# A change to a kernel

A Trainium2 kernel in Tile for eight cores. Each change is traced through the code before it is run; then its result is given, and at the end why.

## The kernel

This version passes the check below.

~~~python
import concourse.bass as bass
from concourse import mybir
from concourse.masks import make_identity
BF = mybir.dt.bfloat16
F32 = mybir.dt.float32
I32 = mybir.dt.int32
AF = mybir.ActivationFunctionType
OP = mybir.AluOpType
CORES = ("core_a", "core_b", "hbm")
EPS = 1e-5
NT = 8
NG = 4
E, F = 8, 512
def input_shard_spec():
    return {"L0_attn_x": (CORES, None, None)}
def kernel(tc, ins, outs):
    nc = tc.nc
    with tc.sbuf_pool(name="sb", bufs=1) as sb, tc.psum_pool(name="ps", bufs=1) as ps:
        with tc.manual_schedule():
            body(tc, nc, ins, outs, sb, ps)
def body(tc, nc, ins, outs, sb, ps):
    V, S, G, P = nc.vector, nc.scalar, nc.gpsimd, nc.tensor
    out = outs[0]
    def tile(shape, dt, name):
        return sb.tile(shape, dt, name=name)
    def pproj(name, shape=(128, 2, 256), dt=F32):
        return ps.tile(list(shape), dt, name=name, tag="proj", bufs=4)
    x_sb = tile([128, 2, 128], BF, "x_sb")
    pk1 = tile([8, 128], BF, "pk1")
    pk2 = tile([2, 128], BF, "pk2")
    bias = tile([128, 1024], BF, "bias")
    wr = tile([8, 128], BF, "wr")
    bvb = tile([128, 1024], BF, "bvb")
    bob = tile([128, 128], BF, "bob")
    wT = {n: tile([128, 1, 1024], BF, n + "T") for n in ("WQ", "WK", "WV", "Wg")}
    woT = tile([128, 8, 128], BF, "woT")
    w1T = tile([128, 1, E * F], BF, "w1T")
    w2T = tile([128, 4, E * 128], BF, "w2T")
    def row(n):
        return ins[n].rearrange("(o c) -> o c", o=1)
    nc.sync.dma_start(out=x_sb[:], in_=ins["L0_attn_x"][0].rearrange("(j p) d -> p j d", p=128))
    nc.scalar.preload_act_table_set("natural_log_exp_and_others")
    nc.scalar.dma_start(out=pk1[:], in_=ins["L0_attn_alpha_logit"].rearrange("h i -> (h i)").rearrange("(n p) -> n p", p=128))
    nc.scalar.dma_start(out=pk2[0:1, :], in_=row("L0_attn_ln_gamma"))
    nc.scalar.dma_start(out=pk2[1:2, :], in_=row("L0_attn_ln_beta"))
    for n in ("WQ", "WK", "WV", "Wg"):
        nc.sync.dma_start_transpose(out=wT[n][:], in_=ins["L0_attn_" + n][:, :])
        if n == "WK":
            nc.sync.dma_start(out=bvb[:], in_=row("L0_attn_bV").to_broadcast([128, 1024]))
    nc.sync.dma_start(out=bob[:], in_=row("L0_attn_bO").to_broadcast([128, 128]))
    nc.sync.dma_start(out=wr[:], in_=ins["L0_ffn_Wr"][:, :])
    nc.sync.dma_start_transpose(out=woT[:], in_=ins["L0_attn_WO"][:, :])
    nc.sync.dma_start_transpose(out=w1T[:], in_=ins["L0_ffn_W1"].rearrange("e f d -> (e f) d"))
    nc.sync.dma_start_transpose(out=w2T[:], in_=ins["L0_ffn_W2"].rearrange("e d f -> (e d) f"))
    def causal(a, pattern):
        G.affine_select(out=a, in_=a, pattern=pattern, compare_op=OP.is_ge, fill=0.0, base=0, channel_multiplier=-1)
    def zero(eng, ap):
        eng.memset(ap.bitcast(F32), 0.0)
    KS = [tile([128, 4, 4, 2, 64], BF, f"KS{i}") for i in range(2)]
    KL = tile([128, NT, 2, 64], BF, "KL")
    warm = tile([128, 512], BF, "warm")
    zero(V, bias[:])
    zero(V, warm[:])
    vb = tile([128, 1], F32, "vb")
    V.memset(vb[:], EPS * EPS)
    mhalf = tile([128, 2], F32, "mhalf")
    V.memset(mhalf[:], -0.5)
    zero(V, KS[0][:].rearrange("p a j q s -> p (a j q s)"))
    ident = tile([128, 128], BF, "ident")
    make_identity(nc, ident[:])
    G.dma_start(out=bias[0:1, :], in_=row("L0_attn_bQ"))
    G.dma_start(out=bias[64:65, :], in_=row("L0_attn_bK"))
    G.dma_start(out=bias[32:33, :], in_=row("L0_attn_bg"))
    iot = tile([128, 73], F32, "iot")
    io8 = tile([128, 8], F32, "io8")
    G.iota(iot[:], pattern=[[-1, 73]], base=8, channel_multiplier=0, allow_small_or_imprecise_dtypes=True)
    zero(G, KS[1][:].rearrange("p a j q s -> p (a j q s)"))
    mask = tile([128, 128], BF, "mask")
    G.memset(mask[:], 1.0)
    causal(mask[:], [[1, 128]])
    def stile(name):
        return ps.tile([128, 512], F32, name=name, tag="S", bufs=4)
    wps = stile("wps")
    def keep_warm(n):
        for i in range(n):
            P.matmul(wps[:], warm[:, 0:128], warm[:], start=True, stop=True)
    keep_warm(3)
    st = tile([128, 2, 6], F32, "st")
    mv = tile([128, 2, 2], F32, "mv")
    lnv = tile([128, 2], F32, "lnv")
    rr = tile([128, 2, 2], F32, "rr")
    xn = tile([128, 2, 128], BF, "xn")
    gbf = tile([128, 2], F32, "gbf")
    lgf = tile([128, 8], F32, "lgf")
    nla = tile([128, 8], F32, "nla")
    xnT = tile([128, 256], BF, "xnT")
    wrT = tile([128, 8], BF, "wrT")
    arg = tile([128, NT, 73], F32, "arg")
    Et = tile([128, NT, 74], BF, "Et")
    Ft = tile([128, NT, 72], BF, "Ft")
    def args(eng, lo, hi):
        n = hi - lo
        eng.tensor_tensor(out=arg[:, lo:hi], in0=nla[:, lo:hi].unsqueeze(2).to_broadcast([128, n, 73]),
                          in1=iot[:].unsqueeze(1).to_broadcast([128, n, 73]), op=OP.mult)
    def exps(lo, hi):
        S.activation(Et[:, lo:hi, 0:73], arg[:, lo:hi], AF.Exp)
    def flip(eng, lo, hi):
        eng.tensor_copy(Ft[:, lo:hi, :], Et[:, lo:hi, 1:73][:, :, ::-1])
    sc = tile([128, 2, 2], F32, "sc")
    v1 = tile([128, 2], F32, "v1")
    def rstd(j):
        S.activation(lnv[:, j:j + 1], mv[:, j, 1:2], AF.Ln, scale=1.0 + EPS, bias=vb[:])
        S.activation(rr[:, 0, j:j + 1], lnv[:, j:j + 1], AF.Exp, scale=-0.5)
    pT = ps.tile([128, 256], BF, name="pT", tag="S", bufs=4)
    def normal(j):
        V.tensor_scalar(out=xn[:, j, :], in0=x_sb[:, j, :], scalar1=mv[:, j, 0:1], scalar2=rr[:, 0, j:j + 1],
                        op0=OP.subtract, op1=OP.mult)
        P.transpose(pT[:, j * 128:(j + 1) * 128], xn[:, j, :], ident[:])
    def affine(j):
        c = slice(j * 128, (j + 1) * 128)
        V.tensor_scalar(out=xnT[:, c], in0=pT[:, c], scalar1=gbf[:, 0:1], scalar2=gbf[:, 1:2], op0=OP.mult, op1=OP.add)
    for j in range(2):
        V.bn_stats(out=st[:, j, :], in_=x_sb[:, j, :])
        V.bn_aggr(out=mv[:, j, :], in_=st[:, j, :])
    V.tensor_scalar(out=v1[:], in0=mv[:, :, 1], scalar1=EPS, scalar2=None, op0=OP.add)
    rstd(0)
    pk1T = pproj("pk1T", (128, 8), BF)
    P.transpose(pk1T[:], pk1[:], ident[0:8, 0:8])
    keep_warm(2)
    V.tensor_scalar_max(lgf[:], pk1T[:], -9.7)
    S.activation(nla[:], lgf[:], AF.Exp, scale=-1.0)
    S.activation(nla[:], nla[:], AF.Ln, bias=1.0)
    pk2T = pproj("pk2T", (128, 2), BF)
    P.transpose(pk2T[:], pk2[:], ident[0:2, 0:2])
    normal(0)
    args(V, 0, 4)
    V.tensor_copy(gbf[:], pk2T[:])
    args(G, 4, 8)
    G.tensor_tensor(out=rr[:, 1, :], in0=v1[:], in1=mhalf[:], op=OP.pow)
    rstd(1)
    exps(0, 4)
    exps(4, 8)
    base = tile([128, 2, 128], F32, "base")
    xl = tile([128, 2, 128], F32, "xl")
    Qr = tile([128, NT, 256], BF, "Qr")
    Kr = tile([128, NT, 256], BF, "Kr")
    Gt = tile([128, NT, 256], BF, "Gt")
    Vt = tile([128, 2, 1024], BF, "Vt")
    QA = tile([128, NT, 128], BF, "QA")
    KA = tile([128, NT, 128], BF, "KA")
    QD = tile([128, NT, 256], BF, "QD")
    QL = tile([128, NT, 2, 64], BF, "QL")
    OG = tile([128, NT, 256], BF, "OG")
    AA = tile([128, 3, 2, NT, 128], BF, "AA")
    zero(G, AA[:, 0, 1, 4:8, :])
    x1 = tile([128, 2, 128], F32, "x1")
    def residual():
        for j in range(2):
            G.tensor_scalar(out=xl[:, j, :], in0=x_sb[:, j, :], scalar1=sc[:, 0, j:j + 1], scalar2=sc[:, 1, j:j + 1],
                            op0=OP.mult, op1=OP.add)
    def residual2():
        G.tensor_tensor(out=base[:], in0=xl[:], in1=bob[:].unsqueeze(1).to_broadcast([128, 2, 128]), op=OP.add)
    def tl(c):
        return slice(4 * c, 4 * c + 4)
    def tk(b):
        return slice(128 * b, 128 * b + 128)
    def copy(eng, dst, src):
        (S.copy if eng is S else V.tensor_copy)(dst, src)
    def bmm(o, rows, i, k, start):
        P.matmul(o, bias[rows, k * 128:(k + 1) * 128], ident[rows, i:i + 1].to_broadcast([rows.stop - rows.start, 128]),
                 start=start, stop=False, skip_group_check=True)
    def wmm(o, n, k, b):
        P.matmul(o, wT[n][:, 0, k * 128:(k + 1) * 128], xnT[:, tk(b)], start=False, stop=True, skip_group_check=True)
    ROW = {"WQ": 0, "Wg": 32, "WK": 64}
    def biases(c, *names):
        t = {n: pproj("p", (128, 4, 128)) for n in names}
        for u in range(4):
            for n in names:
                i = ROW[n]
                bmm(t[n][:, u, :], slice(0, 128) if len(names) == 1 else slice(i, i + 32), i, 4 * c + u, u == 0)
        return t
    def project(n, b, c, t=None):
        t = (t or biases(c, n))[n]
        for u in range(4):
            wmm(t[:, u, :], n, 4 * c + u, b)
        return t
    def qproj(b, c, t=None):
        t = project("WQ", b, c, t)
        return lambda eng=S: copy(eng, Qr[:, tl(c), tk(b)], t[:])
    def kproj(b, c, t=None):
        t = project("WK", b, c, t)
        return lambda eng=S: copy(eng, Kr[:, tl(c), tk(b)], t[:])
    def gproj(b, c, t=None):
        t = project("Wg", b, c, t)
        return lambda: S.activation(Gt[:, tl(c), tk(b)], t[:], AF.Silu)
    def vproj(b, c):
        pv = pproj("pv", (128, 512))
        o = slice(512 * c, 512 * c + 512)
        P.matmul(pv[:], xnT[:, tk(b)], wT["WV"][:, 0, o], start=True, stop=True)
        return lambda: V.tensor_tensor(out=Vt[:, b, o], in0=pv[:], in1=bvb[:, o], op=OP.add)
    def tab(t, c, lo, n, blocks=None):
        v = t[:, tl(c), lo:lo + n]
        return v if blocks is None else v.unsqueeze(2).to_broadcast([128, 4, blocks, n])
    def decayD(b, c):
        a = tl(c)
        V.tensor_tensor(out=QD[:, a, tk(b)].rearrange("p a (b t) -> p a b t", t=16),
                        in0=Qr[:, a, tk(b)].rearrange("p a (b t) -> p a b t", t=16), in1=tab(Et, c, 0, 16, 8), op=OP.mult)
    def decayS(b, c, js=range(4)):
        a, i = tl(c), (2 * b + c) % 2
        k = Kr[:, a, tk(b)].rearrange("p a (h t) -> p a h t", h=2)
        for j in js:
            n = 16 * (j + 1)
            V.tensor_tensor(out=KS[i][:, :, j, :, 0:n], in0=k[:, :, :, 0:n], in1=tab(Ft, c, 56 - 16 * j, n, 2), op=OP.mult)
    def decayQL(eng, b, c):
        a = tl(c)
        eng.tensor_tensor(out=QL[:, a, b], in0=Qr[:, a, 128 * b + 64:128 * b + 128], in1=tab(Et, c, 8, 64), op=OP.mult)
    def decayKL(eng, b, c):
        a = tl(c)
        eng.tensor_tensor(out=KL[:, a, b], in0=Kr[:, a, 128 * b:128 * b + 64], in1=tab(Ft, c, 0, 64), op=OP.mult)
    def decayK0(c):
        a = tl(c)
        G.tensor_tensor(out=KA[:, a, 64:128], in0=Kr[:, a, 64:128], in1=tab(Ft, c, 0, 64), op=OP.mult)
    def decayK1(c):
        a = tl(c)
        G.tensor_tensor(out=KA[:, a, 0:64], in0=KL[:, a, 0], in1=Et[:, a, 72:73].to_broadcast([128, 4, 64]), op=OP.mult)
    def decayQ0(c):
        a = tl(c)
        G.tensor_tensor(out=QA[:, a, 0:64], in0=Qr[:, a, 128:192], in1=tab(Et, c, 8, 64), op=OP.mult)
    def decayQ1(c):
        a = tl(c)
        G.tensor_tensor(out=QA[:, a, 64:128], in0=QL[:, a, 1], in1=Et[:, a, 72:73].to_broadcast([128, 4, 64]), op=OP.mult)
    def half(A, h):
        return A[h][:].rearrange("p (u t) -> p u t", u=4)
    def evac_act(A, i, c, h):
        S.copy(AA[:, i, h, tl(c), :], half(A, h))
    def evac_dve(A, i, c, h):
        V.copy_predicated(AA[:, i, h, tl(c), :], mask[:].bitcast(mybir.dt.uint16).unsqueeze(1).to_broadcast([128, 4, 128]), half(A, h))
    def diag(b, c, h):
        causal(AA[:, b, h, tl(c), :], [[0, 4], [1, 128]])
    def scores(b, c, warmup=0):
        A = [stile("A") for _ in range(2)]
        for _ in range(warmup):
            P.matmul(A[0][:], warm[:, 0:128], warm[:], start=True, stop=True, skip_group_check=True)
        i = (2 * b + c) % 2
        QDb = QD[:, :, tk(b)].rearrange("p a (q j t) -> p a j q t", q=2, j=4)
        for u in range(4):
            for j in range(4):
                for hh in range(2):
                    r = slice(64 * hh, 64 * hh + 64)
                    o = A[hh][:, u * 128:u * 128 + 128].rearrange("p (q j t) -> p j q t", q=2, j=4)
                    P.matmul(o[:, j], KS[i][r, u, j].rearrange("p q s -> p (q s)"), QDb[r, 4 * c + u, j], start=True, stop=True, skip_group_check=True)
        for u in range(4):
            for hh in range(2):
                r = slice(64 * hh, 64 * hh + 64)
                P.matmul(A[hh][0:64, u * 128 + 64:u * 128 + 128], KL[r, 4 * c + u, b, :], QL[r, 4 * c + u, b, :], start=True, stop=True, skip_group_check=True)
        return A
    def cross(c):
        A = [pproj("X", (128, 512)) for _ in range(2)]
        for u in range(4):
            for hh in range(2):
                r = slice(64 * hh, 64 * hh + 64)
                P.matmul(A[hh][:, u * 128:u * 128 + 128], KA[r, 4 * c + u, :], QA[r, 4 * c + u, :], start=True, stop=True, skip_group_check=True)
        return [lambda eng, h=h: copy(eng, AA[:, 2, h, tl(c), :], A[h][:].rearrange("p (u t) -> p u t", u=4)) for h in range(2)]
    def av(b, c):
        O = (stile("O") if b == 0 else pproj("O", (128, 512)))[:].rearrange("p (u t) -> p u t", u=4)
        for u in range(4):
            p = 4 * c + u
            for s in range(b, -1, -1):
                for hh in range(2):
                    h = 2 * p + hh
                    P.matmul(O[64 * hh:64 * hh + 64, u, :], Vt[:, s, 64 * h:64 * h + 64], AA[:, 2 if s < b else b, hh, p, :],
                             start=s == b, stop=s == 0, skip_group_check=True)
        return lambda: V.tensor_tensor(out=OG[:, tl(c), tk(b)], in0=O, in1=Gt[:, tl(c), tk(b)], op=OP.mult)
    st2 = tile([128, 2, 6], F32, "st2")
    mv2 = tile([128, 2, 2], F32, "mv2")
    ve = tile([128, 2], F32, "ve")
    r2 = tile([128, 2], F32, "r2")
    xn2 = tile([128, 2, 128], BF, "xn2")
    x2T = tile([128, 256], BF, "x2T")
    lgt = tile([128, 2, 8], F32, "lgt")
    m8 = tile([128, 2, 8], F32, "m8")
    i8 = tile([128, 2, 8], mybir.dt.uint32, "i8")
    i8f = tile([128, 2, 8], F32, "i8f")
    w12 = tile([128, 2, 2], F32, "w12")
    dl = tile([128, 2], F32, "dl")
    gate = tile([128, 2, 8], F32, "gate")
    g2 = tile([128, 2, 8], F32, "g2")
    hT = tile([128, 2, E, 4, 128], BF, "hT")
    mine = tile([128, 2, 128], BF, "mine")
    xo = tile([128, 2, 128], F32, "xo")
    def wo(j):
        y = pproj("y", (128, 128))
        for p in range(NT):
            P.matmul(y[:], OG[:, p, j * 128:(j + 1) * 128], woT[:, p, :], start=p == 0, stop=p == NT - 1)
        def power():
            V.tensor_scalar(out=ve[:, j:j + 1], in0=mv2[:, j, 1:2], scalar1=EPS, scalar2=None, op0=OP.add)
            G.tensor_tensor(out=r2[:, j:j + 1], in0=ve[:, j:j + 1], in1=mhalf[:, 0:1], op=OP.pow)
        return (lambda: V.tensor_tensor(out=x1[:, j, :], in0=y[:], in1=base[:, j, :], op=OP.add),
                lambda: V.bn_stats(out=st2[:, j, :], in_=x1[:, j, :]),
                lambda: V.bn_aggr(out=mv2[:, j, :], in_=st2[:, j, :]),
                power)
    def ln2(j):
        V.tensor_scalar(out=xn2[:, j, :], in0=x1[:, j, :], scalar1=mv2[:, j, 0:1], scalar2=r2[:, j:j + 1],
                        op0=OP.subtract, op1=OP.mult)
    def ln2t(j):
        pT = pproj("pT2", (128, 128), BF)
        P.transpose(pT[:], xn2[:, j, :], ident[:])
        V.tensor_copy(x2T[:, j * 128:(j + 1) * 128], pT[:])
    def router(j):
        pl = pproj("pl", (128, 8))
        P.matmul(pl[:], x2T[:, j * 128:(j + 1) * 128], wrT[:], start=True, stop=True)
        V.max(out=m8[:, j, :], in_=pl[:])
        V.max_index(out=i8[:, j, :], in_max=m8[:, j, :], in_values=pl[:])
        V.tensor_tensor(out=dl[:, j:j + 1], in0=m8[:, j, 0:1], in1=m8[:, j, 1:2], op=OP.subtract)
        V.tensor_copy(i8f[:, j, :], i8[:, j, :])
        S.activation(dl[:, j:j + 1], dl[:, j:j + 1], AF.Tanh, scale=0.5)
    def gates(j):
        V.tensor_scalar(out=w12[:, j, 0:1], in0=dl[:, j:j + 1], scalar1=0.5, scalar2=0.5, op0=OP.mult, op1=OP.add)
        V.tensor_scalar(out=w12[:, j, 1:2], in0=dl[:, j:j + 1], scalar1=-0.5, scalar2=0.5, op0=OP.mult, op1=OP.add)
        V.tensor_scalar(out=gate[:, j, :], in0=io8[:], scalar1=i8f[:, j, 0:1], scalar2=w12[:, j, 0:1], op0=OP.is_equal, op1=OP.mult)
        V.tensor_scalar(out=g2[:, j, :], in0=io8[:], scalar1=i8f[:, j, 1:2], scalar2=w12[:, j, 1:2], op0=OP.is_equal, op1=OP.mult)
        V.tensor_tensor(out=gate[:, j, :], in0=gate[:, j, :], in1=g2[:, j, :], op=OP.add)
    def f1(j, e):
        ph = stile("ph")
        for k in range(4):
            P.matmul(ph[:, k * 128:(k + 1) * 128], w1T[:, 0, e * F + k * 128:e * F + (k + 1) * 128], x2T[:, j * 128:(j + 1) * 128], start=True, stop=True)
        return lambda: S.activation(hT[:, j, e].rearrange("p k t -> p (k t)"), ph[:], AF.Silu)
    def f1s(j, *es):
        for e in es:
            f1(j, e)()
    pys = {}
    def f2(j, e, alone=False):
        if e % 2 == 0 or alone:
            pys[j, e] = pproj("py", (128, 2, 128))
        else:
            pys[j, e] = pys[j, e - 1]
        for k in range(4):
            P.matmul(pys[j, e][:, e % 2, :], hT[:, j, e, k, :], w2T[:, k, e * 128:(e + 1) * 128], start=k == 0, stop=k == 3)
    def comb(j, e):
        g, acc, y = gate[:, j, e:e + 1], (xo if e % 2 else x1), pys[j, e][:, e % 2, :]
        if e == 1:
            V.tensor_scalar(out=xo[:, j, :], in0=y, scalar1=g, scalar2=None, op0=OP.mult)
        else:
            V.scalar_tensor_tensor(out=acc[:, j, :], in0=y, scalar=g, in1=acc[:, j, :], op0=OP.mult, op1=OP.add)
        if e == E - 1:
            V.tensor_tensor(out=mine[:, j, :], in0=x1[:, j, :], in1=xo[:, j, :], op=OP.add)
    def f2c(j, *es):
        for e in es:
            f2(j, e)
        for e in es:
            comb(j, e)
    every = tile([64, 2, 8, 2, 128], BF, "every")
    def exchange(j):
        with tc.collective(replica_groups=[list(range(8))], shared_outs=[every[:, j]], sems=1) as cc:
            (recv,) = cc.sems
            inc = cc.remote_dma_broadcast_einops(every[:, j], mine[:, j, :], remote_sem=recv, repeat="R (q s) f -> S q R s f", sizes={"s": 2})
            cc.wait_inc(recv, inc, acquire=[every[:, j]])
        nc.sync.dma_start(out=out[:, j * 128:(j + 1) * 128, :].rearrange("r (q s) d -> q r (s d)", s=2), in_=every[:, j].rearrange("q r s d -> q r (s d)"))
    def routerw():
        G.iota(io8[:], pattern=[[1, 8]], base=0, channel_multiplier=0, allow_small_or_imprecise_dtypes=True)
    def routerw2():
        wrp = pproj("wrp", (128, 8), BF)
        P.transpose(wrp[:], wr[:], ident[0:8, 0:8])
        V.tensor_copy(wrT[:], wrp[:])
    b0 = biases(0, "WQ") | biases(0, "WK")
    affine(0)
    flip(V, 0, 4)
    q00 = qproj(0, 0, b0)
    k00 = kproj(0, 0, b0)
    q00()
    k00()
    normal(1)
    flip(V, 4, 8)
    V.tensor_scalar(out=sc[:, 0, :], in0=rr[:, 1, :], scalar1=1.0, scalar2=None, op0=OP.add)
    V.scalar_tensor_tensor(out=sc[:, 1, :], in0=mv[:, :, 0], scalar=-1.0, in1=rr[:, 1, :], op0=OP.mult, op1=OP.mult)
    affine(1)
    q01 = qproj(0, 1)
    k01 = kproj(0, 1)
    zero(G, AA[:, 1, 1, 4:8, :])
    routerw()
    residual()
    decayD(0, 0)
    decayQL(V, 0, 0)
    decayKL(V, 0, 0)
    decayS(0, 0)
    q01()
    k01()
    S.preload_act_table_set("silu_and_others")
    decayQL(G, 0, 1)
    decayKL(G, 0, 1)
    residual2()
    decayK0(0)
    v00 = vproj(0, 0)
    v01 = vproj(0, 1)
    a00 = scores(0, 0, 3)
    decayD(0, 1)
    decayS(0, 1)
    v00()
    routerw2()
    g00 = gproj(0, 0)
    evac_act(a00, 0, 0, 0)
    evac_act(a00, 0, 0, 1)
    diag(0, 0, 0)
    diag(0, 0, 1)
    v01()
    g00()
    a01 = scores(0, 1, 1)
    evac_act(a01, 0, 1, 0)
    diag(0, 1, 0)
    evac_dve(a01, 0, 1, 1)
    g01 = gproj(0, 1)
    g01()
    o00 = av(0, 0)
    o00()
    t10 = biases(0, "WQ", "WK", "Wg")
    o01 = av(0, 1)
    o01()
    q10 = qproj(1, 0, t10)
    q10()
    k10 = kproj(1, 0, t10)
    k10()
    g10 = gproj(1, 0, t10)
    g10()
    decayK1(0)
    decayK0(1)
    y0 = wo(0)
    t11 = biases(1, "WQ", "WK", "Wg")
    q11 = qproj(1, 1, t11)
    q11()
    k11 = kproj(1, 1, t11)
    k11()
    g11 = gproj(1, 1, t11)
    g11()
    decayQ0(0)
    decayD(1, 0)
    decayQL(V, 1, 0)
    y0[0]()
    decayS(1, 0, (0, 1))
    y0[1]()
    decayKL(V, 1, 0)
    y0[2]()
    decayS(1, 0, (2,))
    decayQ1(0)
    y0[3]()
    decayS(1, 0, (3,))
    decayK1(1)
    decayQ0(1)
    a10 = scores(1, 0)
    evac_act(a10, 1, 0, 0)
    evac_act(a10, 1, 0, 1)
    c0 = cross(0)
    ln2(0)
    decayD(1, 1)
    decayQL(V, 1, 1)
    decayQ1(1)
    diag(1, 0, 0)
    diag(1, 0, 1)
    ln2t(0)
    decayKL(V, 1, 1)
    decayS(1, 1)
    c0[0](S)
    c0[1](S)
    f1s(0, 0, 1)
    v10 = vproj(1, 0)
    v10()
    v11 = vproj(1, 1)
    a11 = scores(1, 1)
    evac_act(a11, 1, 1, 0)
    diag(1, 1, 0)
    v11()
    evac_dve(a11, 1, 1, 1)
    c1 = cross(1)
    c1[0](S)
    c1[1](S)
    f1s(0, 2)
    o10 = av(1, 0)
    o10()
    o11 = av(1, 1)
    o11()
    f1s(0, 3)
    router(0)
    f2(0, 0)
    f1s(0, 4)
    y1 = wo(1)
    y1[0]()
    y1[1]()
    y1[2]()
    y1[3]()
    gates(0)
    f2(0, 1)
    f2(0, 2)
    f1s(0, 5)
    f2(0, 3)
    f1s(0, 6)
    ln2(1)
    comb(0, 0)
    comb(0, 1)
    f2(0, 4)
    f1s(0, 7)
    ln2t(1)
    comb(0, 2)
    comb(0, 3)
    f2(0, 5)
    f1s(1, 0, 1)
    router(1)
    comb(0, 4)
    comb(0, 5)
    f2(0, 6)
    f1s(1, 2)
    f2(0, 7)
    comb(0, 6)
    comb(0, 7)
    exchange(0)
    gates(1)
    f1s(1, 3)
    f2c(1, 0, 1)
    f1s(1, 4, 5)
    f2c(1, 2, 3)
    f1s(1, 6, 7)
    f2c(1, 4, 5)
    f2(1, 6, True)
    comb(1, 6)
    f2(1, 7, True)
    comb(1, 7)
    exchange(1)
~~~

## The check

Each version is built for the chip and then run in the instruction-level simulator with its race detector on. The run must end, and the outputs must be finite and agree with the reference within bounds. A version can fail by a data race, a semaphore race, a deadlock, NaN or inf, wrong values, a read of memory that it has not written, or a refusal by the build. The simulator fills memory that was never written with NaN and refuses most reads of bytes that still belong to an earlier tile. Tile gives a tile its slot at its first write; tiles of one tag take their slots in the order in which the code first writes them, while other ready work may be reordered; a deadlock over slots is found when the kernel is built.

## Change 1, to the kernel above

~~~diff
--- before.py
+++ after.py
@@ -28,10 +28,8 @@
     x_sb = tile([128, 2, 128], BF, "x_sb")
     pk1 = tile([8, 128], BF, "pk1")
     pk2 = tile([2, 128], BF, "pk2")
-    bias = tile([128, 1024], BF, "bias")
+    bias = tile([128, 1152], BF, "bias")
     wr = tile([8, 128], BF, "wr")
-    bvb = tile([128, 1024], BF, "bvb")
-    bob = tile([128, 128], BF, "bob")
     wT = {n: tile([128, 1, 1024], BF, n + "T") for n in ("WQ", "WK", "WV", "Wg")}
     woT = tile([128, 8, 128], BF, "woT")
     w1T = tile([128, 1, E * F], BF, "w1T")
@@ -39,15 +37,12 @@
     def row(n):
         return ins[n].rearrange("(o c) -> o c", o=1)
     nc.sync.dma_start(out=x_sb[:], in_=ins["L0_attn_x"][0].rearrange("(j p) d -> p j d", p=128))
-    nc.scalar.preload_act_table_set("natural_log_exp_and_others")
+    nc.scalar.preload_act_table_set("silu_and_others")
     nc.scalar.dma_start(out=pk1[:], in_=ins["L0_attn_alpha_logit"].rearrange("h i -> (h i)").rearrange("(n p) -> n p", p=128))
     nc.scalar.dma_start(out=pk2[0:1, :], in_=row("L0_attn_ln_gamma"))
     nc.scalar.dma_start(out=pk2[1:2, :], in_=row("L0_attn_ln_beta"))
     for n in ("WQ", "WK", "WV", "Wg"):
         nc.sync.dma_start_transpose(out=wT[n][:], in_=ins["L0_attn_" + n][:, :])
-        if n == "WK":
-            nc.sync.dma_start(out=bvb[:], in_=row("L0_attn_bV").to_broadcast([128, 1024]))
-    nc.sync.dma_start(out=bob[:], in_=row("L0_attn_bO").to_broadcast([128, 128]))
     nc.sync.dma_start(out=wr[:], in_=ins["L0_ffn_Wr"][:, :])
     nc.sync.dma_start_transpose(out=woT[:], in_=ins["L0_attn_WO"][:, :])
     nc.sync.dma_start_transpose(out=w1T[:], in_=ins["L0_ffn_W1"].rearrange("e f d -> (e f) d"))
@@ -61,23 +56,24 @@
     warm = tile([128, 512], BF, "warm")
     zero(V, bias[:])
     zero(V, warm[:])
-    vb = tile([128, 1], F32, "vb")
-    V.memset(vb[:], EPS * EPS)
-    mhalf = tile([128, 2], F32, "mhalf")
+    mhalf = tile([128, 4], F32, "mhalf")
     V.memset(mhalf[:], -0.5)
     zero(V, KS[0][:].rearrange("p a j q s -> p (a j q s)"))
+    for r, c0, n in ((0, 0, "bQ"), (64, 0, "bK"), (96, 0, "bV"), (32, 0, "bg"), (96, 1024, "bO")):
+        nc.scalar.dma_start(out=bias[r:r + 1, c0:c0 + (128 if n == "bO" else 1024)], in_=row("L0_attn_" + n))
     ident = tile([128, 128], BF, "ident")
     make_identity(nc, ident[:])
-    G.dma_start(out=bias[0:1, :], in_=row("L0_attn_bQ"))
-    G.dma_start(out=bias[64:65, :], in_=row("L0_attn_bK"))
-    G.dma_start(out=bias[32:33, :], in_=row("L0_attn_bg"))
     iot = tile([128, 73], F32, "iot")
     io8 = tile([128, 8], F32, "io8")
-    G.iota(iot[:], pattern=[[-1, 73]], base=8, channel_multiplier=0, allow_small_or_imprecise_dtypes=True)
-    zero(G, KS[1][:].rearrange("p a j q s -> p (a j q s)"))
+    G.iota(iot[:], pattern=[[1, 73]], base=-8, channel_multiplier=0, allow_small_or_imprecise_dtypes=True)
     mask = tile([128, 128], BF, "mask")
     G.memset(mask[:], 1.0)
     causal(mask[:], [[1, 128]])
+    AA = tile([128, 3, 2, NT, 128], BF, "AA")
+    zero(G, AA[:, 0, 1, :, :])
+    zero(G, AA[:, 1, 1, 4:8, :])
+    S.copy(KS[1][:].rearrange("p a j q s -> p (a j q s)").bitcast(F32).rearrange("p (a s) -> p a s", a=4),
+           warm[:].bitcast(F32).unsqueeze(1).to_broadcast([128, 4, 256]))
     def stile(name):
         return ps.tile([128, 512], F32, name=name, tag="S", bufs=4)
     wps = stile("wps")
@@ -87,30 +83,28 @@
     keep_warm(3)
     st = tile([128, 2, 6], F32, "st")
     mv = tile([128, 2, 2], F32, "mv")
-    lnv = tile([128, 2], F32, "lnv")
     rr = tile([128, 2, 2], F32, "rr")
     xn = tile([128, 2, 128], BF, "xn")
     gbf = tile([128, 2], F32, "gbf")
     lgf = tile([128, 8], F32, "lgf")
-    nla = tile([128, 8], F32, "nla")
+    alpha = tile([128, 8], F32, "alpha")
     xnT = tile([128, 256], BF, "xnT")
     wrT = tile([128, 8], BF, "wrT")
-    arg = tile([128, NT, 73], F32, "arg")
     Et = tile([128, NT, 74], BF, "Et")
     Ft = tile([128, NT, 72], BF, "Ft")
-    def args(eng, lo, hi):
+    def powers(lo, hi):
         n = hi - lo
-        eng.tensor_tensor(out=arg[:, lo:hi], in0=nla[:, lo:hi].unsqueeze(2).to_broadcast([128, n, 73]),
-                          in1=iot[:].unsqueeze(1).to_broadcast([128, n, 73]), op=OP.mult)
-    def exps(lo, hi):
-        S.activation(Et[:, lo:hi, 0:73], arg[:, lo:hi], AF.Exp)
+        G.tensor_tensor(out=Et[:, lo:hi, 0:73], in0=alpha[:, lo:hi].unsqueeze(2).to_broadcast([128, n, 73]),
+                        in1=iot[:].unsqueeze(1).to_broadcast([128, n, 73]), op=OP.pow)
     def flip(eng, lo, hi):
         eng.tensor_copy(Ft[:, lo:hi, :], Et[:, lo:hi, 1:73][:, :, ::-1])
     sc = tile([128, 2, 2], F32, "sc")
-    v1 = tile([128, 2], F32, "v1")
-    def rstd(j):
-        S.activation(lnv[:, j:j + 1], mv[:, j, 1:2], AF.Ln, scale=1.0 + EPS, bias=vb[:])
-        S.activation(rr[:, 0, j:j + 1], lnv[:, j:j + 1], AF.Exp, scale=-0.5)
+    v1 = tile([128, 2, 2], F32, "v1")
+    def variance(i, j):
+        V.tensor_scalar(out=v1[:, i, j:j + 1], in0=mv[:, j, 1:2], scalar1=1.0 if i else 1.0 + EPS, scalar2=EPS if i else EPS * EPS,
+                        op0=OP.mult, op1=OP.add)
+    def rstd(i, j):
+        G.tensor_tensor(out=rr[:, i, j], in0=v1[:, i, j], in1=mhalf[:, 0:j.stop - j.start], op=OP.pow)
     pT = ps.tile([128, 256], BF, name="pT", tag="S", bufs=4)
     def normal(j):
         V.tensor_scalar(out=xn[:, j, :], in0=x_sb[:, j, :], scalar1=mv[:, j, 0:1], scalar2=rr[:, 0, j:j + 1],
@@ -122,25 +116,22 @@
     for j in range(2):
         V.bn_stats(out=st[:, j, :], in_=x_sb[:, j, :])
         V.bn_aggr(out=mv[:, j, :], in_=st[:, j, :])
-    V.tensor_scalar(out=v1[:], in0=mv[:, :, 1], scalar1=EPS, scalar2=None, op0=OP.add)
-    rstd(0)
+        variance(0, j)
+        rstd(0, slice(j, j + 1))
     pk1T = pproj("pk1T", (128, 8), BF)
     P.transpose(pk1T[:], pk1[:], ident[0:8, 0:8])
     keep_warm(2)
     V.tensor_scalar_max(lgf[:], pk1T[:], -9.7)
-    S.activation(nla[:], lgf[:], AF.Exp, scale=-1.0)
-    S.activation(nla[:], nla[:], AF.Ln, bias=1.0)
+    S.activation(alpha[:], lgf[:], AF.Tanh, scale=0.5)
+    V.tensor_scalar(out=alpha[:], in0=alpha[:], scalar1=0.5, scalar2=0.5, op0=OP.mult, op1=OP.add)
     pk2T = pproj("pk2T", (128, 2), BF)
     P.transpose(pk2T[:], pk2[:], ident[0:2, 0:2])
+    V.tensor_copy(gbf[:], pk2T[:])
     normal(0)
-    args(V, 0, 4)
-    V.tensor_copy(gbf[:], pk2T[:])
-    args(G, 4, 8)
-    G.tensor_tensor(out=rr[:, 1, :], in0=v1[:], in1=mhalf[:], op=OP.pow)
-    rstd(1)
-    exps(0, 4)
-    exps(4, 8)
-    base = tile([128, 2, 128], F32, "base")
+    powers(0, 4)
+    powers(4, 8)
+    variance(1, 0)
+    variance(1, 1)
     xl = tile([128, 2, 128], F32, "xl")
     Qr = tile([128, NT, 256], BF, "Qr")
     Kr = tile([128, NT, 256], BF, "Kr")
@@ -151,15 +142,11 @@
     QD = tile([128, NT, 256], BF, "QD")
     QL = tile([128, NT, 2, 64], BF, "QL")
     OG = tile([128, NT, 256], BF, "OG")
-    AA = tile([128, 3, 2, NT, 128], BF, "AA")
-    zero(G, AA[:, 0, 1, 4:8, :])
     x1 = tile([128, 2, 128], F32, "x1")
     def residual():
         for j in range(2):
             G.tensor_scalar(out=xl[:, j, :], in0=x_sb[:, j, :], scalar1=sc[:, 0, j:j + 1], scalar2=sc[:, 1, j:j + 1],
                             op0=OP.mult, op1=OP.add)
-    def residual2():
-        G.tensor_tensor(out=base[:], in0=xl[:], in1=bob[:].unsqueeze(1).to_broadcast([128, 2, 128]), op=OP.add)
     def tl(c):
         return slice(4 * c, 4 * c + 4)
     def tk(b):
@@ -196,8 +183,9 @@
     def vproj(b, c):
         pv = pproj("pv", (128, 512))
         o = slice(512 * c, 512 * c + 512)
-        P.matmul(pv[:], xnT[:, tk(b)], wT["WV"][:, 0, o], start=True, stop=True)
-        return lambda: V.tensor_tensor(out=Vt[:, b, o], in0=pv[:], in1=bvb[:, o], op=OP.add)
+        P.matmul(pv[:], ident[:, 96:97].to_broadcast([128, 128]), bias[:, o], start=True, stop=False)
+        P.matmul(pv[:], xnT[:, tk(b)], wT["WV"][:, 0, o], start=False, stop=True)
+        return lambda eng=S: copy(eng, Vt[:, b, o], pv[:])
     def tab(t, c, lo, n, blocks=None):
         v = t[:, tl(c), lo:lo + n]
         return v if blocks is None else v.unsqueeze(2).to_broadcast([128, 4, blocks, n])
@@ -290,12 +278,13 @@
     xo = tile([128, 2, 128], F32, "xo")
     def wo(j):
         y = pproj("y", (128, 128))
+        P.matmul(y[:], ident[:, 96:97].to_broadcast([128, 128]), bias[:, 1024:1152], start=True, stop=False)
         for p in range(NT):
-            P.matmul(y[:], OG[:, p, j * 128:(j + 1) * 128], woT[:, p, :], start=p == 0, stop=p == NT - 1)
+            P.matmul(y[:], OG[:, p, j * 128:(j + 1) * 128], woT[:, p, :], start=False, stop=p == NT - 1)
         def power():
             V.tensor_scalar(out=ve[:, j:j + 1], in0=mv2[:, j, 1:2], scalar1=EPS, scalar2=None, op0=OP.add)
             G.tensor_tensor(out=r2[:, j:j + 1], in0=ve[:, j:j + 1], in1=mhalf[:, 0:1], op=OP.pow)
-        return (lambda: V.tensor_tensor(out=x1[:, j, :], in0=y[:], in1=base[:, j, :], op=OP.add),
+        return (lambda: V.tensor_tensor(out=x1[:, j, :], in0=y[:], in1=xl[:, j, :], op=OP.add),
                 lambda: V.bn_stats(out=st2[:, j, :], in_=x1[:, j, :]),
                 lambda: V.bn_aggr(out=mv2[:, j, :], in_=st2[:, j, :]),
                 power)
@@ -363,67 +352,65 @@
         P.transpose(wrp[:], wr[:], ident[0:8, 0:8])
         V.tensor_copy(wrT[:], wrp[:])
     b0 = biases(0, "WQ") | biases(0, "WK")
+    b1 = biases(1, "WQ") | biases(1, "WK")
     affine(0)
+    normal(1)
+    q00 = qproj(0, 0, b0)
+    q00()
+    k00 = kproj(0, 0, b0)
+    k00()
     flip(V, 0, 4)
-    q00 = qproj(0, 0, b0)
-    k00 = kproj(0, 0, b0)
-    q00()
-    k00()
-    normal(1)
-    flip(V, 4, 8)
-    V.tensor_scalar(out=sc[:, 0, :], in0=rr[:, 1, :], scalar1=1.0, scalar2=None, op0=OP.add)
-    V.scalar_tensor_tensor(out=sc[:, 1, :], in0=mv[:, :, 0], scalar=-1.0, in1=rr[:, 1, :], op0=OP.mult, op1=OP.mult)
     affine(1)
-    q01 = qproj(0, 1)
-    k01 = kproj(0, 1)
-    zero(G, AA[:, 1, 1, 4:8, :])
-    routerw()
-    residual()
+    q01 = qproj(0, 1, b1)
+    k01 = kproj(0, 1, b1)
     decayD(0, 0)
-    decayQL(V, 0, 0)
-    decayKL(V, 0, 0)
-    decayS(0, 0)
+    decayQL(G, 0, 0)
+    decayKL(G, 0, 0)
     q01()
     k01()
-    S.preload_act_table_set("silu_and_others")
+    v00 = vproj(0, 0)
+    v01 = vproj(0, 1)
+    v00()
+    decayS(0, 0)
+    flip(V, 4, 8)
     decayQL(G, 0, 1)
     decayKL(G, 0, 1)
-    residual2()
-    decayK0(0)
-    v00 = vproj(0, 0)
-    v01 = vproj(0, 1)
-    a00 = scores(0, 0, 3)
+    g00 = gproj(0, 0)
+    a00 = scores(0, 0)
+    v01()
     decayD(0, 1)
+    evac_act(a00, 0, 0, 0)
+    diag(0, 0, 0)
+    evac_dve(a00, 0, 0, 1)
+    g00()
     decayS(0, 1)
-    v00()
-    routerw2()
-    g00 = gproj(0, 0)
-    evac_act(a00, 0, 0, 0)
-    evac_act(a00, 0, 0, 1)
-    diag(0, 0, 0)
-    diag(0, 0, 1)
-    v01()
-    g00()
-    a01 = scores(0, 1, 1)
+    t10 = biases(0, "WQ", "WK", "Wg")
+    q10 = qproj(1, 0, t10)
+    k10 = kproj(1, 0, t10)
+    g10 = gproj(1, 0, t10)
+    q10()
+    k10()
+    a01 = scores(0, 1)
     evac_act(a01, 0, 1, 0)
     diag(0, 1, 0)
     evac_dve(a01, 0, 1, 1)
     g01 = gproj(0, 1)
+    o00 = av(0, 0)
     g01()
-    o00 = av(0, 0)
+    g10()
+    rstd(1, slice(0, 2))
+    V.tensor_scalar(out=sc[:, 0, :], in0=rr[:, 1, :], scalar1=1.0, scalar2=None, op0=OP.add)
+    V.scalar_tensor_tensor(out=sc[:, 1, :], in0=mv[:, :, 0], scalar=-1.0, in1=rr[:, 1, :], op0=OP.mult, op1=OP.mult)
     o00()
-    t10 = biases(0, "WQ", "WK", "Wg")
+    decayD(1, 0)
+    decayQL(V, 1, 0)
     o01 = av(0, 1)
     o01()
-    q10 = qproj(1, 0, t10)
-    q10()
-    k10 = kproj(1, 0, t10)
-    k10()
-    g10 = gproj(1, 0, t10)
-    g10()
+    residual()
+    decayK0(0)
     decayK1(0)
-    decayK0(1)
-    y0 = wo(0)
+    decayKL(V, 1, 0)
+    decayS(1, 0)
     t11 = biases(1, "WQ", "WK", "Wg")
     q11 = qproj(1, 1, t11)
     q11()
@@ -431,18 +418,15 @@
     k11()
     g11 = gproj(1, 1, t11)
     g11()
+    y0 = wo(0)
+    y0[0]()
+    routerw2()
+    y0[1]()
+    y0[2]()
+    y0[3]()
     decayQ0(0)
-    decayD(1, 0)
-    decayQL(V, 1, 0)
-    y0[0]()
-    decayS(1, 0, (0, 1))
-    y0[1]()
-    decayKL(V, 1, 0)
-    y0[2]()
-    decayS(1, 0, (2,))
     decayQ1(0)
-    y0[3]()
-    decayS(1, 0, (3,))
+    decayK0(1)
     decayK1(1)
     decayQ0(1)
     a10 = scores(1, 0)
@@ -455,6 +439,7 @@
     decayQ1(1)
     diag(1, 0, 0)
     diag(1, 0, 1)
+    routerw()
     ln2t(0)
     decayKL(V, 1, 1)
     decayS(1, 1)
@@ -464,10 +449,10 @@
     v10 = vproj(1, 0)
     v10()
     v11 = vproj(1, 1)
+    v11(V)
     a11 = scores(1, 1)
     evac_act(a11, 1, 1, 0)
     diag(1, 1, 0)
-    v11()
     evac_dve(a11, 1, 1, 1)
     c1 = cross(1)
     c1[0](S)
~~~

### Trace

1. The diff, hunk by hunk.
 - `bias` grows to 1152 columns; `bvb`, `bob` and their sync DMAs go.
 - The first table preload becomes `silu_and_others`.
 - `vb` goes and `mhalf` gets 4 columns. Five bias DMAs move to the ACT queue, rows 0, 64, 96, 32, and 96 at column 1024.
 - `iot` becomes -8..64. `AA` is declared early with two GpSimd zeroings, and KS[1] is zeroed by `S.copy` from `warm`.
 - `lnv`, `nla`, `arg` go; `alpha`, `powers`, `variance`, `rstd(i, j)` appear; `v1` is [128,2,2].
 - `base` and `residual2` go.
 - `vproj` and `wo` open with a bias matmul. V evacuation is a copy, on ScalarE by default.
 - The emission order is rearranged: `b1` is taken early, `t10` before scores(0,1), `y0` after `t11`; `routerw`, `routerw2`, `v11` move.

2. Bias rows. `zero(V, bias[:])` covers all 128 rows, 1152 bf16 = 576 fp32 words. The DMAs come after it in the code and write rows inside it; the widest ends at 1024+128=1152. bV and bO went through sync into BF tiles before, so they need no cast. bQ, bK and bg went through GpSimd, which could cast; the printed lines do not show their DRAM dtype, but the neighbouring parameters all load without a cast. For the data of these DMAs the ACT queue waits only for a VectorE memset that waits for nothing on ACT.

3. Does row 96 leak into other biases? Single-name `biases` uses rows 0:128 with `ident[rows, i:i+1]`, one-hot at i=0, 32 or 64, so row 96 is multiplied by 0. Three-name calls use 0:32, 32:64, 64:96. Row 96 lies outside each.

4. New matmuls. `P.matmul(pv[:], ident[:, 96:97].to_broadcast([128, 128]), bias[:, o], start=True, stop=False)` gives out[m,n]=sum_k ident[k,96]*bias[k,n]=bias[96,n]. K=128, M=128, N=512 fp32 is one bank. The stationary step is 0; the Trainium skill's fast weight load range, -1023 to 1024, includes it. The next matmul has start=False over the same columns, whose bits are set, so it adds. In `wo`, 128 bias columns start the group, p=0..6 add, p=7 stops. No other start falls in that bank between. Every `y` column thus gets bO once, and `xl` replaces `base=xl+bO`.

5. Decay table. Old: exp(nla*(8-k)) with nla=-ln(sigmoid), hence sigmoid^(k-8). New: `alpha`=0.5*tanh(l/2)+0.5=sigmoid, raised to k-8. At k=0 and l=-9.7: alpha is about 6.1e-5 and alpha^-8 about 5e33, finite in bf16. Could tanh round to -1 and alpha become 0? tanh(-4.85) is about -0.99988, so no. Cancellation costs about 1e-7/6e-5, or 0.2 % at worst, times 8 at the extreme; ordinary logits lose far less. Large positive logits give alpha=1 and powers of 1.

6. `powers` writes `Et[:, lo:hi, 0:73]`. Column 73 stays unwritten; readers take 0:16, 8:72, 72:73 and `1:73`. No NaN is read. All operands are in SBUF, which GpSimd may access.

7. Layer-norm statistics. `variance(0, j)` gives var*(1+EPS)+EPS², exactly the old Ln argument, and the -0.5 power follows. `variance(1, 0)` and `variance(1, 1)` give var+EPS and are emitted before `rstd(1, slice(0, 2))`. That call has shape [128,2] in `rr[:, 1, 0:2]`, `v1[:, 1, 0:2]`, `mhalf[:, 0:2]`. `sc` comes after, then `residual`, then `y0[0]()`. Each name has its writer first.

8. Zero fills under predicated copies. `evac_dve(a00, 0, 0, 1)` is new: it writes AA[:,0,1,0:4] only where the mask is set. `zero(G, AA[:, 0, 1, :, :])` covers those. a01 half 1 uses 4:8 of the same fill, a11 uses `AA[:, 1, 1, 4:8, :]`, also zeroed. Halves evacuated by ScalarE, (0,0,0), (0,1,0), (1,0,0), (1,0,1), (1,1,0), each have a `diag`. The mask is built earlier.

9. KS[1]: 4*4*2*64=2048 bf16=1024 words, viewed as [4,256]; `warm` is 256 words broadcast 4 times. The shapes agree and `zero(V, warm[:])` precedes. The first use, decayS(0,1), comes later. KS[0] is rewritten by decayS(1,0) after scores(0,0), KS[1] by decayS(1,1) after scores(0,1), as the tile tracking requires.

10. Slots of `proj` (4). pk1T s0, pk2T s1, b0 s2 s3, b1 s0 s1: does b1 block? `lgf` and `gbf` readers are emitted before it, so no. Then pv,pv take s2,s3 after q00(),k00(); g00 takes s0 after q01(). t10 takes s1,s2,s3, freed by k01(),v00(),v01(). g01 takes s0 after g00(). t11 needs three of q10,k10,g10,g01, all evacuated; y0 takes the fourth. wrp follows q11(), c0's two follow k11(),g11(), pT2 follows y0[0](). v10 follows wrp's copy, v11 follows c0[0](S). c1 takes c0[1] and pT2, both read; the two `O` tiles follow v10(),v11(V).

11. Slots of `S`. wps 0, pT 1, a00 2 and 3. a01 needs wps's last write and affine(1), both earlier. o00 and o01 need a00's evacuations, emitted. a10 follows a01's evacuations. Every slot wait points backward in emission, so in-order queues form no cycle.

12. Data order in the moved sequence. flip(0,4) precedes decayKL(G,0,0); flip(4,8) precedes decayKL(G,0,1). decayD, QL, KL, S of (0,0) precede scores(0,0); those of (0,1) precede scores(0,1). q10() and k10() precede decayD(1,0), QL, KL, S. decayK1(0) reads KL[.,0], written; decayQ1(0) reads QL[.,1], written by `decayQL(V, 1, 0)`. decayK0(1), K1(1), Q0(1), Q1(1) all precede cross(1). v00() precedes av(0,0), v01() precedes av(0,1), g00() and g01() precede their multiplies.

13. Late constants. `routerw()` writes io8 before gates(0); `routerw2()` writes wrT before router(0). Tanh and Silu both ran in the earlier version, and the build places a table load wherever the active set lacks a function. Removed names (`base`, `vb`, `nla`, `args`, `lnv`, `bvb`, `bob`) have no remaining user. SBUF use falls.

14. Weighing. No failure was found. The remaining doubts are the zero-step stationary operand and the tanh cancellation near a logit of -9.7. The riskiest new access is the predicated copy of a00 half 1, closed by `zero(G, AA[:, 0, 1, :, :])`. The forecast is that the version passes.

Verdict before the run: it passes the check (chance of passing: 86 in 100).

### Result

The version passed the check.

## Why change 1 passed

A near version produced NaN or inf:

~~~text
concourse.bass_interp.WorkerFailure: Worker process crashed during simulation: 1 (exit code 1), 2 (exit code 1), 3 (exit code 1), 4 (exit code 1), 5 (exit code 1), 6 (exit code 1), 7 (exit code 1), 8 (exit code 1)
Worker 1 raised bass_rust.NonfiniteError: arg_171 has 369 nonfinite elements, 0.9872645547945206%
(The other workers' errors are in this exception's `raised`, and on stderr.)
~~~

From that version to this one (the hunks that bear on the fault; 11 others are left out):

~~~diff
--- before.py
+++ after.py
@@ -62,21 +57,22 @@
     zero(V, bias[:])
     zero(V, warm[:])
-    vb = tile([128, 1], F32, "vb")
-    V.memset(vb[:], EPS * EPS)
-    mhalf = tile([128, 2], F32, "mhalf")
+    mhalf = tile([128, 4], F32, "mhalf")
     V.memset(mhalf[:], -0.5)
     zero(V, KS[0][:].rearrange("p a j q s -> p (a j q s)"))
+    for r, c0, n in ((0, 0, "bQ"), (64, 0, "bK"), (96, 0, "bV"), (32, 0, "bg"), (96, 1024, "bO")):
+        nc.scalar.dma_start(out=bias[r:r + 1, c0:c0 + (128 if n == "bO" else 1024)], in_=row("L0_attn_" + n))
     ident = tile([128, 128], BF, "ident")
     make_identity(nc, ident[:])
-    G.dma_start(out=bias[0:1, :], in_=row("L0_attn_bQ"))
-    G.dma_start(out=bias[64:65, :], in_=row("L0_attn_bK"))
-    G.dma_start(out=bias[32:33, :], in_=row("L0_attn_bg"))
     iot = tile([128, 73], F32, "iot")
     io8 = tile([128, 8], F32, "io8")
-    G.iota(iot[:], pattern=[[-1, 73]], base=8, channel_multiplier=0, allow_small_or_imprecise_dtypes=True)
-    zero(G, KS[1][:].rearrange("p a j q s -> p (a j q s)"))
+    G.iota(iot[:], pattern=[[1, 73]], base=-8, channel_multiplier=0, allow_small_or_imprecise_dtypes=True)
     mask = tile([128, 128], BF, "mask")
     G.memset(mask[:], 1.0)
     causal(mask[:], [[1, 128]])
+    AA = tile([128, 3, 2, NT, 128], BF, "AA")
+    zero(G, AA[:, 0, 1, :, :])
+    zero(G, AA[:, 1, 1, 4:8, :])
+    S.copy(KS[1][:].rearrange("p a j q s -> p (a j q s)").bitcast(F32).rearrange("p (a s) -> p a s", a=4),
+           warm[:].bitcast(F32).unsqueeze(1).to_broadcast([128, 4, 256]))
     def stile(name):
         return ps.tile([128, 512], F32, name=name, tag="S", bufs=4)
@@ -88,28 +84,26 @@
     st = tile([128, 2, 6], F32, "st")
     mv = tile([128, 2, 2], F32, "mv")
-    lnv = tile([128, 2], F32, "lnv")
     rr = tile([128, 2, 2], F32, "rr")
     xn = tile([128, 2, 128], BF, "xn")
     gbf = tile([128, 2], F32, "gbf")
     lgf = tile([128, 8], F32, "lgf")
-    nla = tile([128, 8], F32, "nla")
+    alpha = tile([128, 8], F32, "alpha")
     xnT = tile([128, 256], BF, "xnT")
     wrT = tile([128, 8], BF, "wrT")
-    arg = tile([128, NT, 73], F32, "arg")
     Et = tile([128, NT, 74], BF, "Et")
     Ft = tile([128, NT, 72], BF, "Ft")
-    def args(eng, lo, hi):
+    def powers(lo, hi):
         n = hi - lo
-        eng.tensor_tensor(out=arg[:, lo:hi], in0=nla[:, lo:hi].unsqueeze(2).to_broadcast([128, n, 73]),
-                          in1=iot[:].unsqueeze(1).to_broadcast([128, n, 73]), op=OP.pow if eng is G else OP.mult)
-    def exps(lo, hi):
-        S.activation(Et[:, lo:hi, 0:73], arg[:, lo:hi], AF.Exp)
+        G.tensor_tensor(out=Et[:, lo:hi, 0:73], in0=alpha[:, lo:hi].unsqueeze(2).to_broadcast([128, n, 73]),
+                        in1=iot[:].unsqueeze(1).to_broadcast([128, n, 73]), op=OP.pow)
     def flip(eng, lo, hi):
         eng.tensor_copy(Ft[:, lo:hi, :], Et[:, lo:hi, 1:73][:, :, ::-1])
     sc = tile([128, 2, 2], F32, "sc")
-    v1 = tile([128, 2], F32, "v1")
-    def rstd(j):
-        S.activation(lnv[:, j:j + 1], mv[:, j, 1:2], AF.Ln, scale=1.0 + EPS, bias=vb[:])
-        S.activation(rr[:, 0, j:j + 1], lnv[:, j:j + 1], AF.Exp, scale=-0.5)
+    v1 = tile([128, 2, 2], F32, "v1")
+    def variance(i, j):
+        V.tensor_scalar(out=v1[:, i, j:j + 1], in0=mv[:, j, 1:2], scalar1=1.0 if i else 1.0 + EPS, scalar2=EPS if i else EPS * EPS,
+                        op0=OP.mult, op1=OP.add)
+    def rstd(i, j):
+        G.tensor_tensor(out=rr[:, i, j], in0=v1[:, i, j], in1=mhalf[:, 0:j.stop - j.start], op=OP.pow)
     pT = ps.tile([128, 256], BF, name="pT", tag="S", bufs=4)
     def normal(j):
@@ -123,23 +117,20 @@
         V.bn_stats(out=st[:, j, :], in_=x_sb[:, j, :])
         V.bn_aggr(out=mv[:, j, :], in_=st[:, j, :])
-    V.tensor_scalar(out=v1[:], in0=mv[:, :, 1], scalar1=EPS, scalar2=None, op0=OP.add)
-    rstd(0)
+        variance(0, j)
+        rstd(0, slice(j, j + 1))
     pk1T = pproj("pk1T", (128, 8), BF)
     P.transpose(pk1T[:], pk1[:], ident[0:8, 0:8])
     keep_warm(2)
     V.tensor_scalar_max(lgf[:], pk1T[:], -9.7)
-    S.activation(nla[:], lgf[:], AF.Exp, scale=-1.0)
-    S.activation(nla[:], nla[:], AF.Ln, bias=1.0)
+    S.activation(alpha[:], lgf[:], AF.Tanh, scale=0.5)
+    V.tensor_scalar(out=alpha[:], in0=alpha[:], scalar1=0.5, scalar2=0.5, op0=OP.mult, op1=OP.add)
     pk2T = pproj("pk2T", (128, 2), BF)
     P.transpose(pk2T[:], pk2[:], ident[0:2, 0:2])
+    V.tensor_copy(gbf[:], pk2T[:])
     normal(0)
-    args(V, 0, 4)
-    V.tensor_copy(gbf[:], pk2T[:])
-    args(G, 4, 8)
-    G.tensor_tensor(out=rr[:, 1, :], in0=v1[:], in1=mhalf[:], op=OP.pow)
-    rstd(1)
-    exps(0, 4)
-    exps(4, 8)
-    base = tile([128, 2, 128], F32, "base")
+    powers(0, 4)
+    powers(4, 8)
+    variance(1, 0)
+    variance(1, 1)
     xl = tile([128, 2, 128], F32, "xl")
     Qr = tile([128, NT, 256], BF, "Qr")
~~~

The easiest place to break is the decay table, because `powers` raises a base to exponents directly. `iot` now holds -8 to 64, and `alpha` is sigmoid of a logit clamped by `V.tensor_scalar_max(lgf[:], pk1T[:], -9.7)`. So `alpha` lies between about 6.1e-5 and 1. The largest power is alpha^-8 = e^77.6, about 5e33, below the fp32 and bf16 limit of about 3.4e38. The positive exponents only shrink it.

The near version kept `nla` = -ln(sigmoid) and `base=8` with step -1, but used `op=OP.pow if eng is G else OP.mult`. `args(G, 4, 8)` therefore computed nla^8 down to nla^-64 instead of a product. A base below about 0.25 overflows at -64. The message names `arg` and 369 elements at 0.98726 %, which is 369 of 37376 = 128 × 4 × 73: the size of one half of `arg`. Both calls write a half of that size; only the GpSimd half is computed with `pow`. For a positive finite `nla`, only a small base under a negative exponent can leave the fp32 range; the message prints no values.

The passing version pairs `pow` with `alpha` and reversed exponents. The kernel before the change was protected by `op=OP.mult` on both engines. The deciding rule is arithmetic in the code: a power of a base in (0, 1] with exponent no lower than -8, under that clamp, stays finite.

The trace in hindsight. The forecast was right. Step 5 decided it: it rewrote the old exponential as sigmoid^(k-8), bounded alpha^-8 at about 5e33 and excluded a zero base. Recounting gives e^77.6, the same size. Steps 10 and 11, recounted, give the same slot order with every release emitted earlier. The result settles, for the build and the simulator only, one of the two doubts of step 14, the zero-step stationary operand, but not the tanh cancellation near a logit of -9.7. Chip behaviour of both is not run. Step 2 left the DRAM dtype of the biases open, since it is not printed; the accepted build shows that the DMAs issued from ScalarE are legal there. Step 13 leaned on unseen table-load placement.

To carry over. When an exponential of a product is replaced by a power, check that the base, the sign and direction of the exponents and the operator change together, then bound the extreme power by the clamp against the fp32 range.
